# A change to a kernel

A Trainium2 kernel in raw Bass. Each change is traced through the code before it is run; then its result is given, and at the end why.

## The inputs

From the reference program:

~~~python
kernel_name = 'mk_seq_preln_d1_jaxref_r8_90a8a0'
~~~

The reference program's inputs, by name, type and shape:

~~~text
L0_attn_hidden_states: float32 [4, 512, 512]
L0_attn_Wq: float32 [4096, 512]
L0_attn_Wk: float32 [1024, 512]
L0_attn_Wv: float32 [1024, 512]
L0_attn_Wo: float32 [512, 4096]
L0_attn_Wg: float32 [4096, 512]
L0_attn_Win: float32 [32, 512]
L0_attn_dt_bias: float32 [32]
L0_attn_A_log_bias: float32 [32]
L0_attn_gnorm_w: float32 [128]
L0_ffn_W: float32 [512, 512]
L0_ffn_b: float32 [512]
L0_ffn_Wq: float32 [256, 512]
L0_ffn_Wk: float32 [256, 512]
L0_ffn_A: float32 [8, 16, 512]
L0_ffn_Bm: float32 [8, 512, 16]
~~~

## The kernel

This version passes the check below. Parts that the changes do not touch are left out, as marked.

~~~python
from contextlib import ExitStack
import numpy as np
import concourse.bass as bass
from concourse import mybir
ALU = mybir.AluOpType
ACT = mybir.ActivationFunctionType
AX = mybir.AxisListType
F32 = mybir.dt.float32
F32R = mybir.dt.float32r
P = 128
B, L, HID = 4, 512, 512
H, KVH, D = 32, 8, 128
C = 128
HG = H // KVH
NC = L // C
KT = HID // P
NT = B * NC
GW = HG * D
EPS = 1e-5
E, DK, R = 8, 32, 16
NORM_SLOTS = 3
# ... lines 22 to 24 left out
T_DT, T_NEGG, T_EXPG, T_W = range(TAB)
def wait_ge(engine, sem, count):
    if not isinstance(count, int) or count > 0:
        engine.wait_ge(sem, count)
# ... lines 29 to 36 left out
def wide(pe, out, pairs, half=None):
    for i, (lhs, rhs) in enumerate(pairs):
        if half and i == len(pairs) // 2:
            wait_ge(pe, *half)
        for j, (a, e) in enumerate(((0, 0), (1, 0), (0, 1))):
            mm = pe.matmul(out, lhs[a], rhs[e], start=(i == 0 and j == 0), stop=(i == len(pairs) - 1 and j == 2))
    return mm
# ... lines 44 to 48 left out
def rotate(dve, keep, bank, s):
    half, x = D // 2, bank[:, :, :].rearrange("p h t -> p (h t)")
# ... lines 51 to 54 left out
def add_rope(pool, keep, n, b, r):
# ... lines 56 to 58 left out
    pool.tensor_tensor(out, keep["rope_a"][:, s, :], keep["rope_b"][:, s, :], ALU.add).then_inc(keep["roped"], 1)
def norm_stage(nc, io, keep):
    shared, tab, ident, g_dram, w_raw, wkv, wq, wg = (keep[k] for k in (
        "shared", "tab", "ident", "g_dram", "w_raw", "wkv", "wq", "wg"))
    assert B * H == P
    with ExitStack() as ctx:
        def sb(name, shape, dt=F32):
            return ctx.enter_context(nc.sbuf_tensor(name, shape, dt))
        def pb(name, shape):
            return ctx.enter_context(nc.psum_tensor(name, shape, F32))
        def sem(name):
            return ctx.enter_context(nc.semaphore(name))
        xin = sb("n_xin", [P, NT, HID])
        stats = sb("n_stats", [P, NT, 6])
        mv = sb("n_mv", [P, NT, 2])
        var = sb("n_var", [P, NT])
        rstd = sb("n_rstd", [P, NT])
        mhalf = sb("n_mhalf", [P, NT])
        xn = sb("n_xn", [P, NORM_SLOTS, HID])
        xt = sb("n_xt", [P, NORM_SLOTS, KT, P])
# ... lines 79 to 87 left out
        x_in = [sem(f"n_x_in{b}") for b in range(B)]
        x_first = sem("n_x_first")
        small_in = sem("n_small_in")
        kv_in, q_in, g_in, trig_in = sem("n_kv_in"), sem("n_q_in"), sem("n_g_in"), sem("n_trig_in")
        unit_done, rope_terms, roped, v_set = sem("n_unit_done"), keep["rope_terms"], keep["roped"], keep["v_set"]
        w_hi, w_lo = sem("n_w_hi"), sem("n_w_lo")
        const_set, acol_set = sem("n_const_set"), sem("n_acol_set")
        stats_set, mv_set, var_set, rstd_set, xn_set = (sem(f"n_{n}_set") for n in ("stats", "mv", "var", "rstd", "xn"))
        xt_done, xt_saved, lo_set, dt_done = sem("n_xt_done"), sem("n_xt_saved"), sem("n_lo_set"), sem("n_dt_done")
        pre_set, ex_set, u1_set, df_set, rc_set, ln_set, log_set = (sem(f"n_{n}_set") for n in (
            "pre", "ex", "u1", "df", "rc", "ln", "log"))
        gg_set, G_set, wexp_set = sem("n_gg_set"), sem("n_G_set"), sem("n_wexp_set")
        row_set = [sem(f"n_row_set{k}") for k in range(TAB)]
        tabs_done, tabs_saved, g_out = sem("n_tabs_done"), sem("n_tabs_saved"), sem("n_g_out")
# ... lines 102 to 106 left out
        def _(sp):
            def load_x(b):
                sp.dma_start(xin[:, b * NC:(b + 1) * NC, :],
                             io["x"][b * L:(b + 1) * L, :].rearrange("(c p) n -> p c n", p=P)).then_inc(x_in[b], 16)
            sp.dma_start(xin[:, 0:2, :], io["x"][0:2 * P, :].rearrange("(c p) n -> p c n", p=P)).then_inc(x_first, 16)
            sp.dma_start(xin[:, 2:NC, :], io["x"][2 * P:L, :].rearrange("(c p) n -> p c n", p=P)).then_inc(x_in[0], 16)
            sp.dma_start(win[:, :, :], io["win_t"].rearrange("(k p) h -> p k h", p=P)).then_inc(small_in, 16)
            load_x(1)
            for b in range(B):
                at = slice(b * H, (b + 1) * H)
                sp.dma_start(hcol[at, 0:1], io["dt_bias"].rearrange("(h a) -> h a", a=1)).then_inc(small_in, 16)
                sp.dma_start(hcol[at, 1:2], io["A_log_bias"].rearrange("(h a) -> h a", a=1)).then_inc(small_in, 16)
            load_x(2)
            sp.dma_start(part(w_raw, 0), kv_piece(io, 0)).then_inc(kv_in, 16)
            load_x(3)
            for i in (1, 2):
                sp.dma_start(part(w_raw, i), half_piece(io["wq_t"], 0, i)).then_inc(q_in, 16)
            sp.dma_start(keep["cos"][:, :], io["cos_t"]).then_inc(trig_in, 16)
            sp.dma_start(keep["sin"][:, :], io["sin_t"]).then_inc(trig_in, 16)
            sp.wait_ge(w_lo, 3)
            for i in (1, 2):
                sp.dma_start(part(w_raw, i), half_piece(io["wg_t"], 0, i)).then_inc(g_in, 16)
# ... lines 129 to 132 left out
        def _(pool):
            def w_low(j, w, i):
                pool.wait_ge(w_hi, j + 1)
                pool.tensor_tensor(dst(w[1], i), part(w_raw, i), dst(w[0], i).bitcast(F32), ALU.subtract).then_inc(w_lo, 1)
            pool.memset(ident[:, :], 0.0).then_inc(const_set, 1)
# ... lines 138 to 142 left out
            for b in range(B):
                c0, c1 = b * NC, (b + 1) * NC
                pool.wait_ge(mv_set, c1)
                pool.tensor_scalar(var[:, c0:c1], mv[:, c0:c1, 1], EPS, None, ALU.add).then_inc(var_set, 1)
                pool.wait_ge(var_set, b + 1)
                pool.tensor_tensor(rstd[:, c0:c1], var[:, c0:c1], mhalf[:, c0:c1], ALU.pow).then_inc(rstd_set, 1)
# ... lines 149 to 160 left out
        def _(dve):
            def statistics(b):
# ... lines 163 to 167 left out
                for i in range(b * NC, (b + 1) * NC):
                    dve.wait_ge(stats_set, i + 1)
                    dve.bn_aggr(mv[:, i, :], stats[:, i, :]).then_inc(mv_set, 1)
            def normalise(i):
                if i % NC == 0:
                    dve.wait_ge(rstd_set, i // NC + 1)
                if i >= NORM_SLOTS:
                    dve.wait_ge(xt_done, i - NORM_SLOTS + 1)
                dve.tensor_scalar(xn[:, i % NORM_SLOTS, :], xin[:, i, :], mv[:, i, 0:1], rstd[:, i:i + 1],
                                  ALU.subtract, ALU.mult).then_inc(xn_set, 1)
            def low_part(i):
                dve.wait_ge(xt_saved, i + 1)
                dve.tensor_tensor(x_part(1, i), xt[:, i % NORM_SLOTS], x_part(0, i).bitcast(F32), ALU.subtract).then_inc(lo_set, 1)
# ... lines 181 to 201 left out
            dve.tensor_scalar(u1[:, :], ex[:, :], 1.0, None, ALU.add).then_inc(u1_set, 1)
            dve.wait_ge(u1_set, 1)
            dve.scalar_tensor_tensor(df[:, :], u1[:, :], -1.0, ex[:, :], ALU.add, ALU.subtract).then_inc(df_set, 1)
# ... lines 205 to 208 left out
            dve.tensor_tensor(df[:, :], df[:, :], rc[:, :], ALU.mult).then_inc(df_set, 1)
            dve.wait_ge(df_set, 2)
            dve.wait_ge(log_set, 1)
            dve.tensor_tensor(ln[:, :], ln[:, :], df[:, :], ALU.subtract).then_inc(ln_set, 1)
            dve.wait_ge(ln_set, 1)
            dve.scalar_tensor_tensor(rows[:, T_DT, :], pre[:, :], 0.0, ln[:, :], ALU.max, ALU.add).then_inc(row_set[T_DT], 1)
            dve.wait_ge(row_set[T_DT], 1)
            dve.wait_ge(acol_set, 1)
            dve.tensor_scalar(gg[:, :], rows[:, T_DT, :], hcol[:, 2:3], -1.0, ALU.mult, ALU.mult).then_inc(gg_set, 1)
            dve.wait_ge(gg_set, 1)
            for c in range(NC):
                at = slice(c * C, (c + 1) * C)
# ... lines 221 to 223 left out
            dve.tensor_scalar(rows[:, T_NEGG, :], G[:, :], -1.0, None, ALU.mult).then_inc(row_set[T_NEGG], 1)
            rotate_tile(3)
            dve.wait_ge(wexp_set, 1)
            dve.tensor_tensor(rows[:, T_W, :], rows[:, T_DT, :], wexp[:, :], ALU.mult).then_inc(row_set[T_W], 1)
            rotate_tile(4)
        @block.scalar
        def _(act):
            def halves(i):
                act.wait_ge(xt_done, i + 1)
                act.activation(x_part(0, i), pt[i % 2][:, :, :], ACT.Copy)
                if i >= NORM_SLOTS:
                    act.wait_ge(dt_done, i - NORM_SLOTS + 1)
                    act.wait_ge(lo_set, i - NORM_SLOTS + 1)
                act.activation(xt[:, i % NORM_SLOTS, :, :], pt[i % 2][:, :, :], ACT.Copy).then_inc(xt_saved, 1)
            def w_high(w, i, loaded, count):
                act.wait_ge(loaded, count)
                act.activation(dst(w[0], i), part(w_raw, i), ACT.Copy).then_inc(w_hi, 1)
            act.wait_ge(small_in, 16 * (1 + 2 * B))
            act.activation(hcol[:, 2:3], hcol[:, 1:2], ACT.Exp).then_inc(acol_set, 1)
            for i in range(NT):
# ... lines 244 to 250 left out
                if i == 13:
                    act.wait_ge(unit_done, 2)
                    act.activation(keep["v_t"][:, :], p_proj[1][:, :, :].rearrange("p h t -> p (h t)"), ACT.Copy).then_inc(v_set, 1)
            act.wait_ge(dt_done, NT)
            act.activation(ab[:, :], pdt[:, :], ACT.Abs, bias=hcol[:, 0:1]).then_inc(pre_set, 1)
            act.wait_ge(pre_set, 1)
            act.activation(ex[:, :], ab[:, :], ACT.Exp, scale=-1.0).then_inc(ex_set, 1)
            act.activation(pre[:, :], pdt[:, :], ACT.Identity, bias=hcol[:, 0:1]).then_inc(pre_set, 1)
# ... lines 259 to 265 left out
            for c in range(NC):
                at = slice(c * C, (c + 1) * C)
# ... lines 268 to 270 left out
            for j, k in enumerate((T_DT, T_NEGG, T_EXPG, T_W)):
                act.wait_ge(tabs_done, j + 1)
                act.activation(tab[:, :, k, :], ptab[k][:, :, :], ACT.Copy).then_inc(tabs_saved, 1)
        @block.tensor
        def _(pe):
            pe.wait_ge(const_set, 4)
            pe.wait_ge(small_in, 16 * (1 + 2 * B))
            def turn(i):
                pe.wait_ge(xn_set, i + 1)
                if i >= 2:
                    pe.wait_ge(xt_saved, i - 1)
                for k in range(KT):
                    t = pe.transpose(pt[i % 2][:, k, :], xn[:, i % NORM_SLOTS, k * P:(k + 1) * P], ident[:, :])
                t.then_inc(xt_done, 1)
            def dt_rows(i):
                b, c = i // NC, i % NC
                pe.wait_ge(xt_saved, i + 1)
# ... lines 288 to 302 left out
            for i in range(NT):
# ... lines 304 to 306 left out
                if i == 9:
                    pe.wait_ge(w_lo, 1)
                    pe.wait_ge(lo_set, NC)
# ... lines 310 to 318 left out
def attention_stage(nc, io, keep):
    shared, tab, ident, g_dram, z_dram = (keep[k] for k in ("shared", "tab", "ident", "g_dram", "z_dram"))
    with ExitStack() as ctx:
        def sb(name, shape, dt=F32):
            return ctx.enter_context(nc.sbuf_tensor(name, shape, dt))
        def pb(name):
            return ctx.enter_context(nc.psum_tensor(name, [P, HG, P], F32))
        def sem(name):
            return ctx.enter_context(nc.semaphore(name))
# ... lines 328 to 350 left out
        before = sb("before", [P, C])
        z = sb("z", [P, HG, D])
        z_t = sb("z_t", [P, 2, HG, C])
# ... lines 354 to 357 left out
        w_in = [sem(f"w_in{i}") for i in range(3)]
        g_in = [sem(f"g_in{i}") for i in range(2)]
        z_out = keep["z_out"]
        unit_done, unit_free = sem("unit_done"), sem("unit_free")
        score_done, intra_done, inter_done = sem("score_done"), sem("intra_done"), sem("inter_done")
        cst_done, zt_done, tok_done = sem("cst_done"), sem("zt_done"), sem("tok_done")
        probs_set, state_set, y_set, z_set = sem("probs_set"), sem("state_set"), sem("y_set"), sem("z_set")
        rope_terms, roped, v_set = keep["rope_terms"], keep["roped"], keep["v_set"]
        kv_split, q_split, g_split = sem("kv_split"), sem("q_split"), sem("g_split")
        kv_hi, q_hi, g_hi = sem("kv_hi"), sem("q_hi"), sem("g_hi")
        decay_set, tanh_set, yint_set = sem("decay_set"), sem("tanh_set"), sem("yint_set")
        squares_set, zt_saved, tok_saved = sem("squares_set"), sem("zt_saved"), sem("tok_saved")
        masked_set, xc_set, xw_set = sem("masked_set"), sem("xc_set"), sem("xw_set")
        mask_set, qk_hi_set, qk_lo_set = sem("mask_set"), sem("qk_hi_set"), sem("qk_lo_set")
        svar_set, srstd_set, stab_set, const_set = sem("svar_set"), sem("srstd_set"), sem("stab_set"), sem("const_set")
        block = ctx.enter_context(nc.Block())
        GATE_UNIT, K_UNIT, V_UNIT, Q_UNIT = (0, 3, 5, 7), 1, 2, (4, 6, 8, 9)
        def unit(n, at):
            if isinstance(n, int) and n == B * KVH - 1:
                at = GATE_UNIT.index(at)
# ... lines 378 to 400 left out
        def _(sp):
            def load_kv(g):
                sp.dma_start(part(w_raw, 0), kv_piece(io, g)).then_inc(w_in[0], 16)
            def load_half(w, g, i):
                sp.dma_start(part(w_raw, i), half_piece(io[w], g, i)).then_inc(w_in[i], 16)
# ... lines 406 to 408 left out
            def first():
                load_g(0, 0, 0)
                load_g(0, 0, 1)
                sp.dma_start(keep["gn"][:, :], io["gnorm_w"].rearrange("(p a) -> p a", a=1)).then_inc(keep["gn_in"], 16)
            def step(g, b, n):
                if not ahead(n):
                    for s in range(2):
                        sp.wait_ge(z_out[s], 16 * 2 * (n - 2))
# ... lines 417 to 444 left out
            def store_z(g, b, n, c):
                sp.wait_ge(zt_saved, NC * n + c + 1)
                sp.dma_start(z_dram[b * NC + c, :, bass.ds(g * HG, HG), :], z_t[:, c % 2]).then_inc(z_out[c % 2], 16)
# ... lines 448 to 450 left out
        def _(pe):
# ... lines 452 to 459 left out
            def next_unit(g, b, n, at):
# ... lines 461 to 469 left out
                project(pe, keep, w, w0, (b + 1) % B, bank(n, b, at)).then_inc(unit_done, 1)
# ... lines 471 to 482 left out
            def scores(n, b, c):
# ... lines 484 to 487 left out
                wide(pe, p_score[:, :, :], [([w[:, :] for w in k_part], [w[:, :, :] for w in q_part])]).then_inc(score_done, 1)
# ... lines 489 to 494 left out
            def inter(n, b, c):
                wait_ge(pe, state_set, 3 * n + c)
                wait_ge(pe, yint_set, 3 * n + c - 1)
                for h in range(HG):
                    mm = pe.matmul(p_inter[:, h, :], q[b % 2][:, h, c * C:(c + 1) * C], state[:, c % 2, h, :],
                                   start=True, stop=True)
                mm.then_inc(inter_done, 1)
            def intra(n, c):
# ... lines 503 to 506 left out
                for h in range(HG):
                    mm = pe.matmul(p_intra[:, h, :], probs[:, c % 2, h, :], xc[:, c % 2, h, :], start=True, stop=True)
                mm.then_inc(intra_done, 1)
            def z_turn(n, c):
# ... lines 511 to 513 left out
                for h in range(HG):
                    t = pe.transpose(p_zt[:, h, :], z[:, h, :], ident[:, :])
# ... lines 516 to 519 left out
            def first_heads(n, some):
                if not ahead(n):
                    pe.wait_ge(tok_saved, 2 * n + 2)
                    heads(pe, keep, p_tok[:, :, :].rearrange("p h t -> p (h t)"), 0, 0, 0, opening=True, some=some)
# ... lines 524 to 556 left out
            z_turn(B * KVH - 1, 3)
        @block.vector
        def _(dve):
            def split(w, pieces, hi_sem, done, g):
                for j, i in enumerate(pieces):
                    dve.wait_ge(hi_sem, len(pieces) * g + (j + 1 - len(pieces)))
                    lo = dve.tensor_tensor(dst(w[1], i), part(w_raw, i), dst(w[0], i).bitcast(F32), ALU.subtract)
                lo.then_inc(done, 1)
            def g_low(g, i):
                dve.wait_ge(g_hi, 2 * g - 2 + i)
                dve.tensor_tensor(dst(wg[1], i), part(w_raw, i), dst(wg[0], i).bitcast(F32), ALU.subtract).then_inc(g_split, 1)
            def rotate_next(g, b, n, at, r):
                if not ahead(n):
                    return
                u = unit(n, at)
                dve.wait_ge(unit_done, u + 1)
                wait_ge(dve, roped, ROPED * (n + 1) + r - 1)
                rotate(dve, keep, bank(n, b, at), (b + 1 + r) % 2)
# ... lines 575 to 579 left out
            def make_gate(g, b, n, c):
                m, u = NC * n + c, unit(n, GATE_UNIT[c])
                dve.wait_ge(tanh_set, m + 1)
                dve.scalar_tensor_tensor(gate[:, c % 2, :], tanh[:, :], 1.0,
                                         bank(n, b, GATE_UNIT[c])[:, :, :].rearrange("p h t -> p (h t)"),
                                         ALU.add, ALU.mult).then_inc(unit_free, 1)
            def make_probs(n, c):
# ... lines 587 to 589 left out
                dve.tensor_tensor(probs[:, c % 2], p_score[:, :, :], probs[:, c % 2], ALU.mult).then_inc(probs_set, 1)
            def qk_low(n, b, c):
                dve.wait_ge(qk_hi_set, NC * n + c + 1)
                at = slice(c * C, (c + 1) * C)
                dve.tensor_tensor(q_part[1][:, :, :], q[b % 2][:, :, at], q_part[0][:, :, :].bitcast(F32), ALU.subtract)
                dve.tensor_tensor(k_part[1][:, :], k[:, b % 2, at], k_part[0][:, :].bitcast(F32), ALU.subtract).then_inc(qk_lo_set, 1)
            def make_state(n, c):
# ... lines 597 to 599 left out
                else:
                    for h in range(HG):
                        s = dve.scalar_tensor_tensor(state[:, (c + 1) % 2, h, :], state[:, c % 2, h, :],
                                                     chunk_decay[:, c, h:h + 1], p_cst[:, h, :], ALU.mult, ALU.add)
                s.then_inc(state_set, 1)
            def make_y(n, c):
# ... lines 606 to 610 left out
                else:
                    wait_ge(dve, yint_set, 3 * n + c)
                    dve.tensor_tensor(y[:, :, :], p_intra[:, :, :], y_int[:, :, :], ALU.add).then_inc(y_set, 1)
            def make_z(n, c):
# ... lines 615 to 617 left out
                for h in range(HG):
                    zz = dve.scalar_tensor_tensor(z[:, h, :], y[:, h, :], srstd[:, c, h:h + 1],
                                                  gate[:, c % 2, h * D:(h + 1) * D], ALU.mult, ALU.mult)
                zz.then_inc(z_set, 1)
            def opening_lows(n, pieces):
                if not ahead(n):
                    for k in pieces:
                        opening_low(dve, keep, k)
# ... lines 626 to 669 left out
        def _(act):
            def split(w, pieces, done, g, loads):
                for i in pieces:
                    act.wait_ge(w_in[i], 16 * loads)
                    act.activation(dst(w[0], i), part(w_raw, i), ACT.Copy).then_inc(done, 1)
            def make_decay(n, b, c):
# ... lines 676 to 680 left out
                for h in range(HG):
                    e = act.activation(probs[:, c % 2, h, :], g_row[:, c % 2, h, :], ACT.Exp,
                                       bias=stab[:, b % 2, c, T_NEGG, h:h + 1])
# ... lines 684 to 689 left out
            def qk_high(n, b, c):
                act.wait_ge(roped, ROPED * (n + 1))
                wait_ge(act, score_done, NC * n + c)
                at = slice(c * C, (c + 1) * C)
                act.activation(q_part[0][:, :, :], q[b % 2][:, :, at], ACT.Copy)
                act.activation(k_part[0][:, :], k[:, b % 2, at], ACT.Copy).then_inc(qk_hi_set, 1)
            def scale_inter(n, b, c):
                act.wait_ge(inter_done, 3 * n + c)
                wait_ge(act, y_set, NC * n + c)
                for h in range(HG):
                    s = act.activation(y_int[:, h, :], p_inter[:, h, :], ACT.Copy, scale=stab[:, b % 2, c, T_EXPG, h:h + 1])
# ... lines 701 to 707 left out
            def save_z(n, c):
                m = NC * n + c
                act.wait_ge(zt_done, m + 1)
                wait_ge(act, z_out[c % 2], 16 * (2 * n + c // 2))
                act.activation(z_t[:, c % 2, :, :], p_zt[:, :, :], ACT.Copy).then_inc(zt_saved, 1)
            def save_v(n):
# ... lines 714 to 716 left out
                act.activation(v_tok[:, :, :], p_tok[:, :, :], ACT.Copy).then_inc(tok_saved, 1)
            def save_k(n):
                act.wait_ge(tok_done, 2 * n + 2)
                act.activation(k_tok[:, 0:NC - 1, :], p_tok[:, 0:NC - 1, :], ACT.Copy).then_inc(tok_saved, 1)
# ... lines 721 to 769 left out
            save_z(B * KVH - 1, 3)
        @block.gpsimd
        def _(pool):
            def step_tables(g, b, n):
                pool.tensor_copy(stab[:, b % 2], tab[:, :, :, bass.ds(g * HG + b * H, HG)]).then_inc(stab_set, 1)
            def mask(n, c):
                pool.wait_ge(g_in[c % 2], 16 * (2 * n + c // 2 + 1))
                pool.tensor_tensor(g_row[:, c % 2], g_row[:, c % 2], before[:, :].unsqueeze(1).to_broadcast([P, HG, C]),
                                   ALU.add).then_inc(masked_set, 1)
            def scaled_v(out, b, c, which):
                v = v_tok[:, c, :].unsqueeze(1).to_broadcast([P, HG, D])
                w = stab[:, b % 2, c, which, :].unsqueeze(2).to_broadcast([P, HG, D])
                return pool.tensor_tensor(out[:, c % 2], v, w, ALU.mult)
# ... lines 783 to 794 left out
            def rms(n, c):
                m = NC * n + c
                pool.wait_ge(squares_set, m + 1)
                pool.tensor_tensor(svar[:, c, :], ssum[:, c, :], eps4[:, :], ALU.add).then_inc(svar_set, 1)
# ... lines 799 to 832 left out
                    make_xc(n + 1, b + 1, 0)
                    make_xw(n + 1, b + 1, 0)
                rms(n, 3)
                if ahead(n):
                    add_rope(pool, keep, n + 1, b + 1, 3)
                    add_rope(pool, keep, n + 1, b + 1, 4)
            steps(pool, first, step)
HP = 8
NP = H // HP
WH = 2
# ... lines 843 to 853 stand in the diff
def number(i, j):
    return len(OPENING) + NP * (i - 2) + j
def load_z_piece(sp, keep, i, j, slot):
    sp.dma_start(keep["raw"][slot], keep["z_dram"][bass.ds(i, 1), :, j * HP:(j + 1) * HP, :].rearrange(
        "a p h t -> p (a h t)")).then_inc(keep["raw_in"][slot], 16)
def load_opening(sp, io, keep, k):
    if k >= SLOTS:
        sp.wait_ge(keep["lo_set"], k - SLOTS + 1)
    kind, a = OPENING[k][:2]
    if kind == Z:
# ... lines 864 to 869 stand in the diff
                         keep["raw_in"][k % SLOTS], 16)
def wo_part(keep, e, h, n):
    return keep["shared"][:, h:h + n, e, :] if h < H // 2 else keep["wo_rest"][:, h - H // 2:h - H // 2 + n, e, :]
def split_high(act, keep, slot, raw_slot):
    act.activation(keep["z_hi"][slot], keep["raw"][raw_slot].rearrange("p (h t) -> p h t", h=HP),
                   ACT.Copy).then_inc(keep["hi_set"], 1)
def split_low(dve, keep, slot, raw_slot):
    dve.tensor_tensor(keep["z_lo"][slot], keep["raw"][raw_slot].rearrange("p (h t) -> p h t", h=HP),
                      keep["z_hi"][slot].bitcast(F32), ALU.subtract).then_inc(keep["lo_set"], 1)
def opening_high(act, keep, k):
    act.wait_ge(keep["raw_in"][k % SLOTS], 16 * (k // SLOTS + 1))
    kind, a = OPENING[k][:2]
    if kind == Z:
        wait_ge(act, keep["heads_done"], 2 * OPENING[k][2] + a - 1)
# ... lines 884 to 889 stand in the diff
def opening_low(dve, keep, k):
    dve.wait_ge(keep["hi_set"], k + 1)
    kind, a = OPENING[k][:2]
    if kind == Z:
# ... lines 894 to 899 stand in the diff
                                 keep["gn"][:, 0:1], wo_part(keep, 0, a * WH, WH).bitcast(F32),
                                 ALU.mult, ALU.subtract).then_inc(keep["lo_set"], 1)
def heads(pe, keep, out, s, j, slot, opening=False, some=range(HP)):
    z_hi, z_lo = keep["z_hi"], keep["z_lo"]
    for h in some:
        hh = j * HP + h
        if opening and h % WH == 0:
            pe.wait_ge(keep["lo_set"], 1 + max(OPENING.index((Z, s, j)), OPENING.index((WO, hh // WH))))
        for t, (a, e) in enumerate(((z_hi, 0), (z_lo, 0), (z_hi, 1))):
            mm = pe.matmul(out, a[slot][:, h, :], wo_part(keep, e, hh, 1).rearrange("p a n -> p (a n)"),
                           start=(hh == 0 and t == 0), stop=(hh == H - 1 and t == 2))
    if some[-1] == HP - 1:
        mm.then_inc(keep["heads_done"], 1)
def output_stage(nc, io, keep):
    ident, raw_in, z_out, hi_set, lo_set, heads_done, z_hi, z_lo = (keep[k] for k in (
        "ident", "raw_in", "z_out", "hi_set", "lo_set", "heads_done", "z_hi", "z_lo"))
    tokens = keep["tokens"]
    SCALE = 1.0 / float(np.sqrt(np.float32(DK)))
    with ExitStack() as ctx:
        def sb(name, shape, dt=F32):
            return ctx.enter_context(nc.sbuf_tensor(name, shape, dt))
        def pb(name, shape=(P, HID)):
            return ctx.enter_context(nc.psum_tensor(name, list(shape), F32))
        def sem(name):
# ... lines 924 to 955 stand in the diff
            first()
            step(0, 0, True)
            step(1, 1, True)
            with engine.Fori(1, NT // 2 - 1) as pair:
                step(2 * pair, 0, True)
                step(2 * pair + 1, 1, True)
            step(NT - 2, 0, True)
            step(NT - 1, 1, False)
        def has_before(i):
            return not (isinstance(i, int) and i == 0)
        def has_ahead(i, by):
            return not (isinstance(i, int) and i + by >= NT)
        def ahead(i):
            same = [(i + 1, j) for j in range(1, NP)] if has_before(i) and has_ahead(i, 1) else []
            return same + ([(i + 2, 0)] if has_ahead(i, 2) else [])
        @block.sync
        def _(sp):
            def load_x(i, s):
                sp.dma_start(tokens[:, s, :], io["x"][bass.ds(i * P, P), :]).then_inc(x_in[s], 16)
            def first():
                for k in range(LOADED_EARLY, len(OPENING)):
                    load_opening(sp, io, keep, k)
# ... lines 978 to 987 stand in the diff
                    store(i - 1, 1 - s)
                load_z(ahead(i)[1:2])
                if has_next:
                    wait_ge(sp, out_sent[1 - s], 8 * (i - s) + 16 * s)
                    load_x(i + 1, 1 - s)
# ... lines 993 to 1000 stand in the diff
            tiles(sp, first, step)
            store(NT - 1, 1)
            for s in range(2):
                sp.wait_ge(out_sent[s], 16 * NT // 2)
        @block.tensor
        def _(pe):
            def wo_piece(i, s, j):
                pe.wait_ge(lo_set, number(i, j) + 1)
                if j == 0:
                    pe.wait_ge(x1_set, i - 1)
# ... lines 1011 to 1032 stand in the diff
                        pe.matmul(p_f[:, :], xt_part[a][:, kt, :], ws[:, kt, e, :], start=(kt == 0 and a == e == 0), stop=False)
# ... lines 1034 to 1049 stand in the diff
                if has_next:
                    wo_piece(i + 1, 1 - s, 0)
                turn_x(i)
                if has_next:
                    wo_piece(i + 1, 1 - s, 1)
                experts(i)
                dense(i)
                if has_next:
                    wo_piece(i + 1, 1 - s, 2)
                turn_hw(i)
                if has_next:
                    wo_piece(i + 1, 1 - s, 3)
                combine(i)
            tiles(pe, first, step)
        @block.vector
# ... lines 1065 to 1076 stand in the diff
                dve.wait_ge(x_in[s], 8 * (i - s) + 16)
                dve.tensor_tensor(x1, p_out[s], x1, ALU.add).then_inc(x1_set, 1)
                dve.wait_ge(x1_set, i + 1)
                dve.bn_stats(stats[:, :], x1).then_inc(stats_set, 1)
                dve.wait_ge(c_set, 2)
                dve.wait_ge(stats_set, i + 1)
# ... lines 1083 to 1116 stand in the diff
                dve.wait_ge(x1b_set, i + 1)
                dve.tensor_tensor(x1, p_f[:, :], x1, ALU.add).then_inc(res_set, 1)
            tiles(dve, first, step)
# ... lines 1120 to 1128 stand in the diff
            def step(i, s, has_next):
                for ii, j in ahead(i)[0:1]:
# ... lines 1131 to 1146 stand in the diff
                act.wait_ge(hwt_done, i + 1)
                act.activation(hwt[:, :], p_hwt[:, :], ACT.Copy).then_inc(hwt_saved, 1)
                for ii, j in ahead(i)[3:]:
                    z_high(ii, j)
            tiles(act, first, step)
        @block.gpsimd
# ... lines 1153 to 1166 stand in the diff
        def sb(stack, name, shape, dt=F32):
            return stack.enter_context(nc.sbuf_tensor(name, shape, dt))
        keep = {"g_dram": nc.dram_tensor("g_scratch", [NC, B, KVH, HG, C], F32).ap(),
                "z_dram": nc.dram_tensor("z_scratch", [NT, P, H, C], F32).ap(),
                "ident": sb(ctx, "ident", [P, P]),
                "w_raw": [sb(ctx, f"w_raw{i}", [P, 2 * GW]) for i in range(3)],
                "shared": sb(ctx, "shared", [P, H // 2, 2, HID], F32R),
                "gn": sb(ctx, "gn", [P, 1]),
                "p_tok": ctx.enter_context(nc.psum_tensor("p_tok", [P, HG, P], F32))}
        assert B * KT == H // 2 and L == HID
        keep["wq"] = [sb(ctx, f"wq_{part_}", [P, KT, GW], F32R) for part_ in ("hi", "lo")]
        keep["q0"] = sb(ctx, "q0", [P, HG, L])
        keep["z_out"] = [ctx.enter_context(nc.semaphore(f"z_out{i}")) for i in range(2)]
        keep["raw_in"] = [ctx.enter_context(nc.semaphore(f"raw_in{i}")) for i in range(SLOTS)]
        for name in ("gn_in", "hi_set", "lo_set", "heads_done", "rope_terms", "roped", "v_set"):
            keep[name] = ctx.enter_context(nc.semaphore(name))
        keep["raw"] = [r[:, :] for r in keep["w_raw"]] + [keep["q0"][:, 0:2, :].rearrange("p h t -> p (h t)")]
        keep["tokens"] = keep["q0"][:, 2:4, :]
# ... lines 1185 to 1187 left out
        with ExitStack() as inner:
# ... lines 1189 to 1196 left out
            for name, width in (("wkv", 2 * D), ("wg", GW)):
                keep[name] = [sb(inner, f"{name}_{part_}", [P, KT, width], F32R) for part_ in ("hi", "lo")]
            norm_stage(nc, io, keep)
            attention_stage(nc, io, keep)
        output_stage(nc, io, keep)
def rope_tables():
    inv = (1.0 / np.float32(10000.0) ** (np.arange(0, D, 2, dtype=np.float32) / np.float32(D))).astype(np.float32)
    ang = np.arange(L, dtype=np.float32)[:, None] * inv
    cos, sin = np.cos(ang).T, np.sin(ang).T
    return (np.ascontiguousarray(np.concatenate([cos, cos]), np.float32),
            np.ascontiguousarray(np.concatenate([-sin, sin]), np.float32))
def kernel(**inputs):
    import numpy as _np
# ... lines 1210 to 1212 left out
    a = {k: _np.asarray(v) for k, v in inputs.items()}
    cos, sin = rope_tables()
    t = _np.ascontiguousarray
    by_group = lambda w, n: t(w.reshape(KVH, n, HID).transpose(0, 2, 1))
    arrays = {
        "x": t(a["L0_attn_hidden_states"].reshape(B * L, HID)),
        "win_t": t(a["L0_attn_Win"].T),
        "dt_bias": t(a["L0_attn_dt_bias"]),
        "A_log_bias": t(a["L0_attn_A_log_bias"]),
        "gnorm_w": t(a["L0_attn_gnorm_w"]),
        "wq_t": by_group(a["L0_attn_Wq"], GW),
        "wg_t": by_group(a["L0_attn_Wg"], GW),
        "wkv_t": t(_np.concatenate([by_group(a["L0_attn_Wk"], D), by_group(a["L0_attn_Wv"], D)], axis=2)),
# ... lines 1226 to 1233 stand in the diff
    }
    nc = _bacc.Bacc("TRN2", target_bir_lowering=False, num_devices=1)
    io = {k: nc.dram_tensor(f"in_{k}", v.shape, _mybir.dt.from_np(v.dtype), kind="ExternalInput").ap()
          for k, v in arrays.items()}
    io["out"] = nc.dram_tensor("out_dram", (B * L, HID), _mybir.dt.float32, kind="ExternalOutput").ap()
    build(nc, io)
    r = _run(nc, [{f"in_{k}": v for k, v in arrays.items()}], core_ids=[0])
    return r.results[0]["out_dram"].reshape(B, L, HID)
~~~

## The check

Each version is built for the chip and then run in the instruction-level simulator with its race detector on. The run must end, and the outputs must be finite and agree with the reference within bounds. A version can fail by a data race, a semaphore race, a deadlock, NaN or inf, wrong values, a read of memory that it has not written, or a refusal by the build. The simulator fills memory that was never written with NaN and refuses most reads of bytes that still belong to an earlier tile.

## Change 1, to the kernel above

~~~diff
--- before.py
+++ after.py
@@ -843,11 +843,13 @@
 NW = H // WH
 WPZ = HP // WH
 SLOTS = 4
-Z, WO, WS = "z", "wo", "ws"
+ZSLOTS = 2
+QA = E * DK + E * R // 2
+Z, WO, WS, WQA = "z", "wo", "ws", "wqa"
 OPENING = [(Z, 0, 0), (WO, 0), (Z, 1, 0), (WO, 1), (WO, 2), (WO, 3), (WO, 4), (WO, 5),
            (WO, 6), (WO, 7), (Z, 0, 1), (WO, 8), (Z, 1, 1), (WO, 9),
            (WO, 10), (WO, 11), (Z, 0, 2), (WO, 12), (Z, 1, 2), (WO, 13),
-           (WO, 14), (WO, 15), (Z, 0, 3), (Z, 1, 3)] + [(WS, kt) for kt in range(KT)]
+           (WO, 14), (WO, 15), (Z, 0, 3), (Z, 1, 3)] + [(w, kt) for w in (WQA, WS) for kt in range(KT)]
 SPLIT_EARLY = 8
 LOADED_EARLY = SPLIT_EARLY + SLOTS
 assert len(OPENING) % SLOTS == 0 and WH * (SPLIT_EARLY - 2) <= (B - 1) * KT
@@ -864,6 +866,8 @@
         load_z_piece(sp, keep, a, OPENING[k][2], k % SLOTS)
     elif kind == WS:
         sp.dma_start(keep["raw"][k % SLOTS][:, 0:HID], io["w_t"][a * P:(a + 1) * P, :]).then_inc(keep["raw_in"][k % SLOTS], 16)
+    elif kind == WQA:
+        sp.dma_start(keep["raw"][k % SLOTS][:, 0:2 * QA], io["wqa_t"][a * P:(a + 1) * P, :]).then_inc(keep["raw_in"][k % SLOTS], 16)
     else:
         sp.dma_start(keep["raw"][k % SLOTS].rearrange("p (h n) -> p h n", h=WH),
                      io["wo_t"][a * WH * P:(a + 1) * WH * P, :].rearrange("(h p) n -> p h n", p=P)).then_inc(
@@ -884,6 +888,8 @@
         split_high(act, keep, a, k % SLOTS)
     elif kind == WS:
         act.activation(keep["ws"][:, a, 0, :], keep["raw"][k % SLOTS][:, 0:HID], ACT.Copy).then_inc(keep["hi_set"], 1)
+    elif kind == WQA:
+        act.activation(keep["wqa"][:, a, 0, :], keep["raw"][k % SLOTS][:, 0:2 * QA], ACT.Copy).then_inc(keep["hi_set"], 1)
     else:
         act.activation(wo_part(keep, 0, a * WH, WH), keep["raw"][k % SLOTS].rearrange("p (h n) -> p h n", h=WH), ACT.Copy,
                        scale=keep["gn"][:, 0:1]).then_inc(keep["hi_set"], 1)
@@ -894,6 +900,9 @@
         split_low(dve, keep, a, k % SLOTS)
     elif kind == WS:
         dve.tensor_tensor(keep["ws"][:, a, 1, :], keep["raw"][k % SLOTS][:, 0:HID], keep["ws"][:, a, 0, :].bitcast(F32),
+                          ALU.subtract).then_inc(keep["lo_set"], 1)
+    elif kind == WQA:
+        dve.tensor_tensor(keep["wqa"][:, a, 1, :], keep["raw"][k % SLOTS][:, 0:2 * QA], keep["wqa"][:, a, 0, :].bitcast(F32),
                           ALU.subtract).then_inc(keep["lo_set"], 1)
     else:
         dve.scalar_tensor_tensor(wo_part(keep, 1, a * WH, WH), keep["raw"][k % SLOTS].rearrange("p (h n) -> p h n", h=WH),
@@ -924,32 +933,29 @@
             return ctx.enter_context(nc.semaphore(name))
         keep["wo_rest"] = sb("wo_rest", [P, H // 2, 2, HID], F32R)
         ws = keep["ws"] = sb("ws", [P, KT, 2, HID], F32R)
-        xn = sb("xn", [P, HID])
-        xt = sb("xt", [P, KT, P])
+        keep["wqa"] = wqa = sb("wqa", [P, KT, 2, 2 * QA], F32R)
+        free = [keep["raw"][i].rearrange("p (a n) -> p a n", a=2) for i in (ZSLOTS, ZSLOTS + 1)]
+        xn, bias, bm = free[0][:, 0], free[0][:, 1], free[1][:, 0]
+        keys, qk = (free[1][:, 1, i * E * DK:(i + 1) * E * DK].rearrange("p (e d) -> p e d", e=E) for i in range(2))
         xt_part = [sb(f"xt_{n}", [P, KT, P], F32R) for n in ("hi", "lo")]
         stats, mv, var, rstd, mhalf = sb("stats", [P, 6]), sb("mv", [P, 2]), sb("var", [P, 1]), sb("rstd", [P, 1]), sb("mh", [P, 1])
         eps = sb("eps", [P, 1])
-        keys = sb("keys", [P, E, DK])
-        qk = sb("qk", [P, E, DK])
         sc, ew = sb("sc", [P, E]), sb("ew", [P, E])
         mx, nmx, den, rden = (sb(n, [P, 1]) for n in ("mx", "nmx", "den", "rden"))
-        hw, hwn = sb("hw", [P, E, R]), sb("hwn", [P, E * R])
+        hwn = sb("hwn", [P, 2, E // 2, R])
         hwt = sb("hwt", [P, P])
-        wqk = sb("wqk", [P, KT, 2 * E * DK])
-        wa = sb("wa", [P, KT, E * R])
-        bm = sb("bm", [P, HID])
-        bias = sb("bias", [P, HID])
         p_out = [keep["p_tok"][:, :, :].rearrange("p h t -> p (h t)"), pb("p_out1")[:, :]]
-        p_xt, p_qk, p_h, p_hwt, p_f = pb("p_xt", (P, KT, P)), pb("p_qk"), pb("p_h", (P, E * R)), pb("p_hwt", (P, P)), pb("p_f")
+        p_xt, p_hwt, p_f = pb("p_xt", (P, KT, P)), pb("p_hwt", (P, P)), pb("p_f")
+        p_qa = [pb(f"p_qa{i}", (P, QA)) for i in range(2)]
         small_in = sem("small_in")
         x_in = [sem(f"x_in{i}") for i in range(2)]
         out_sent = [sem(f"out_sent{i}") for i in range(2)]
         x1_set, x1b_set, stats_set, mv_set, var_set, rstd_set, xn_set = (sem(s) for s in (
             "x1_set", "x1b_set", "stats_set", "mv_set", "var_set", "rstd_set", "xn_set"))
-        xt_done, xt_saved, qk_done, keys_saved, prod_set, sc_set, mx_set, nmx_set, ew_set = (sem(s) for s in (
-            "xt_done", "xt_saved", "qk_done", "keys_saved", "prod_set", "sc_set", "mx_set", "nmx_set", "ew_set"))
-        rden_set, hw_set, hwn_set, hwt_done, hwt_saved, f_done, res_set, c_set = (sem(s) for s in (
-            "rden_set", "hw_set", "hwn_set", "hwt_done", "hwt_saved", "f_done", "res_set", "c_set"))
+        xt_done, qk_done, keys_saved, prod_set, sc_set, mx_set, nmx_set, ew_set = (sem(s) for s in (
+            "xt_done", "qk_done", "keys_saved", "prod_set", "sc_set", "mx_set", "nmx_set", "ew_set"))
+        rden_set, hwn_set, hwt_done, hwt_saved, f_done, res_set, c_set = (sem(s) for s in (
+            "rden_set", "hwn_set", "hwt_done", "hwt_saved", "f_done", "res_set", "c_set"))
         xt_hi_set, xt_lo_set = sem("xt_hi_set"), sem("xt_lo_set")
         block = ctx.enter_context(nc.Block())
         def tiles(engine, first, step):
@@ -978,10 +984,9 @@
                 load_x(0, 0)
                 for s in range(2):
                     sp.wait_ge(z_out[s], 16 * B * KVH * NC // 2)
-                sp.dma_start(bias[:, :], io["b"].rearrange("(a n) -> a n", a=1).to_broadcast([P, HID])).then_inc(small_in, 16)
-                sp.dma_start(wqk[:, :, :], io["wqk_t"].rearrange("(k p) n -> p k n", p=P)).then_inc(small_in, 16)
-                sp.dma_start(wa[:, :, :], io["a_t"].rearrange("(k p) n -> p k n", p=P)).then_inc(small_in, 16)
-                sp.dma_start(bm[:, :], io["bm_t"]).then_inc(small_in, 16)
+                sp.wait_ge(lo_set, len(OPENING))
+                sp.dma_start(bias, io["b"].rearrange("(a n) -> a n", a=1).to_broadcast([P, HID])).then_inc(small_in, 16)
+                sp.dma_start(bm, io["bm_t"]).then_inc(small_in, 16)
             def step(i, s, has_next):
                 load_z(ahead(i)[0:1])
                 if has_before(i):
@@ -993,8 +998,8 @@
                 load_z(ahead(i)[2:])
             def load_z(pieces):
                 for i, j in pieces:
-                    sp.wait_ge(lo_set, number(i, j) - SLOTS + 1)
-                    load_z_piece(sp, keep, i, j, j % SLOTS)
+                    sp.wait_ge(lo_set, number(i, j) - ZSLOTS + 1)
+                    load_z_piece(sp, keep, i, j, j % ZSLOTS)
             def store(i, s):
                 sp.wait_ge(res_set, i + 1)
                 sp.dma_start(io["out"][bass.ds(i * P, P), :], tokens[:, s, :]).then_inc(out_sent[s], 16)
@@ -1011,22 +1016,18 @@
                 heads(pe, keep, p_out[s], s, j, j % 2)
             def turn_x(i):
                 pe.wait_ge(xn_set, i + 1)
-                wait_ge(pe, xt_hi_set, i)
+                wait_ge(pe, xt_lo_set, i)
                 for kt in range(KT):
                     t = pe.transpose(p_xt[:, kt, :], xn[:, kt * P:(kt + 1) * P], ident[:, :])
                 t.then_inc(xt_done, 1)
             def experts(i):
-                pe.wait_ge(xt_saved, i + 1)
-                wait_ge(pe, prod_set, i)
-                for kt in range(KT):
-                    mm = pe.matmul(p_qk[:, :], xt[:, kt, :], wqk[:, kt, :], start=(kt == 0), stop=(kt == KT - 1))
-                mm.then_inc(qk_done, 1)
-                wait_ge(pe, hw_set, i)
-                for kt in range(KT):
-                    mm = pe.matmul(p_h[:, :], xt[:, kt, :], wa[:, kt, :], start=(kt == 0), stop=(kt == KT - 1))
-                mm.then_inc(qk_done, 1)
+                pe.wait_ge(xt_lo_set, i + 1)
+                wait_ge(pe, hwn_set, i)
+                for half in range(2):
+                    at = slice(half * QA, (half + 1) * QA)
+                    wide(pe, p_qa[half][:, :], [([x[:, kt, :] for x in xt_part], [wqa[:, kt, e, at] for e in range(2)])
+                                                for kt in range(KT)]).then_inc(qk_done, 1)
             def dense(i):
-                pe.wait_ge(xt_lo_set, i + 1)
                 wait_ge(pe, res_set, i)
                 for kt in range(KT):
                     for a, e in ((0, 0), (1, 0), (0, 1)):
@@ -1034,16 +1035,16 @@
             def turn_hw(i):
                 pe.wait_ge(hwn_set, i + 1)
                 wait_ge(pe, hwt_saved, i)
-                pe.transpose(p_hwt[:, :], hwn[:, :], ident[:, :]).then_inc(hwt_done, 1)
+                pe.transpose(p_hwt[:, :], hwn[:, :, :, :].rearrange("p a e r -> p (a e r)"), ident[:, :]).then_inc(hwt_done, 1)
             def combine(i):
                 pe.wait_ge(hwt_saved, i + 1)
-                pe.matmul(p_f[:, :], hwt[:, :], bm[:, :], start=False, stop=True).then_inc(f_done, 1)
+                pe.matmul(p_f[:, :], hwt[:, :], bm, start=False, stop=True).then_inc(f_done, 1)
             def first():
                 for j in range(NP):
                     for s in range(2):
                         if (s, j) != (0, 0):
                             heads(pe, keep, p_out[s], s, j, s, opening=True)
-                pe.wait_ge(small_in, 64)
+                pe.wait_ge(small_in, 32)
                 pe.wait_ge(lo_set, len(OPENING))
             def step(i, s, has_next):
                 has_next = has_next and not (isinstance(i, int) and i == 0)
@@ -1065,12 +1066,14 @@
         def _(dve):
             def z_low(i, j):
                 dve.wait_ge(hi_set, number(i, j) + 1)
-                split_low(dve, keep, j % 2, j % SLOTS)
+                split_low(dve, keep, j % 2, j % ZSLOTS)
             def first():
+                for k in range(SPLIT_EARLY, len(OPENING)):
+                    opening_low(dve, keep, k)
+                for s in range(2):
+                    dve.wait_ge(z_out[s], 16 * B * KVH * NC // 2)
                 dve.memset(mhalf[:, :], -0.5).then_inc(c_set, 1)
                 dve.memset(eps[:, :], EPS).then_inc(c_set, 1)
-                for k in range(SPLIT_EARLY, len(OPENING)):
-                    opening_low(dve, keep, k)
             def step(i, s, has_next):
                 x1 = tokens[:, s, :]
                 dve.wait_ge(heads_done, NP * (i + 1) if has_before(i) else 2 * NP - 1)
@@ -1083,34 +1086,33 @@
                 dve.bn_aggr(mv[:, :], stats[:, :]).then_inc(mv_set, 1)
                 dve.wait_ge(rstd_set, i + 1)
                 wait_ge(dve, xt_done, i)
-                dve.tensor_scalar(xn[:, :], x1, mv[:, 0:1], rstd[:, 0:1], ALU.subtract, ALU.mult).then_inc(xn_set, 1)
+                dve.tensor_scalar(xn, x1, mv[:, 0:1], rstd[:, 0:1], ALU.subtract, ALU.mult).then_inc(xn_set, 1)
                 for ii, j in ahead(i)[:1]:
                     z_low(ii, j)
                 dve.wait_ge(xt_hi_set, i + 1)
                 wait_ge(dve, f_done, i)
-                dve.tensor_tensor(xt_part[1][:, :, :], xt[:, :, :], xt_part[0][:, :, :].bitcast(F32),
+                dve.tensor_tensor(xt_part[1][:, :, :], p_xt[:, :, :], xt_part[0][:, :, :].bitcast(F32),
                                   ALU.subtract).then_inc(xt_lo_set, 1)
                 for ii, j in ahead(i)[1:2]:
                     z_low(ii, j)
                 dve.wait_ge(keys_saved, i + 1)
-                dve.tensor_tensor(qk[:, :, :], p_qk[:, 0:E * DK].rearrange("p (e d) -> p e d", e=E), keys[:, :, :],
+                dve.tensor_tensor(qk, p_qa[0][:, 0:E * DK].rearrange("p (e d) -> p e d", e=E), keys,
                                   ALU.mult).then_inc(prod_set, 1)
                 dve.wait_ge(prod_set, i + 1)
-                dve.tensor_reduce(sc[:, :], qk[:, :, :], AX.X, ALU.add).then_inc(sc_set, 1)
+                dve.tensor_reduce(sc[:, :], qk, AX.X, ALU.add).then_inc(sc_set, 1)
                 dve.wait_ge(sc_set, i + 1)
                 dve.reduce_max(mx[:, :], sc[:, :], AX.X).then_inc(mx_set, 1)
                 dve.wait_ge(mx_set, i + 1)
                 dve.tensor_scalar(nmx[:, :], mx[:, :], -SCALE, None, ALU.mult).then_inc(nmx_set, 1)
                 dve.wait_ge(ew_set, i + 1)
                 dve.reciprocal(rden[:, :], den[:, :]).then_inc(rden_set, 1)
-                dve.wait_ge(qk_done, 2 * i + 2)
-                dve.tensor_tensor(hw[:, :, :], p_h[:, :].rearrange("p (e r) -> p e r", e=E),
-                                  ew[:, :].unsqueeze(2).to_broadcast([P, E, R]), ALU.mult).then_inc(hw_set, 1)
-                dve.wait_ge(hw_set, i + 1)
                 dve.wait_ge(rden_set, i + 1)
                 wait_ge(dve, hwt_done, i)
-                dve.tensor_scalar(hwn[:, :], hw[:, :, :].rearrange("p e r -> p (e r)"), rden[:, 0:1], None,
-                                  ALU.mult).then_inc(hwn_set, 1)
+                for half in range(2):
+                    some = slice(half * E // 2, (half + 1) * E // 2)
+                    h = dve.scalar_tensor_tensor(hwn[:, half], p_qa[half][:, E * DK:].rearrange("p (e r) -> p e r", r=R), rden[:, 0:1],
+                                                 ew[:, some].unsqueeze(2).to_broadcast([P, E // 2, R]), ALU.mult, ALU.mult)
+                h.then_inc(hwn_set, 1)
                 for ii, j in ahead(i)[2:]:
                     z_low(ii, j)
                 dve.wait_ge(f_done, i + 1)
@@ -1120,9 +1122,9 @@
         @block.scalar
         def _(act):
             def z_high(i, j):
-                act.wait_ge(raw_in[j % SLOTS], 16 * (len(OPENING) // SLOTS - 1 + i))
+                act.wait_ge(raw_in[j % ZSLOTS], 16 * (len(OPENING) // SLOTS + NP // ZSLOTS * (i - 2) + j // ZSLOTS + 1))
                 act.wait_ge(heads_done, NP * i + j - 1)
-                split_high(act, keep, j % 2, j % SLOTS)
+                split_high(act, keep, j % 2, j % ZSLOTS)
             def first():
                 for k in range(SPLIT_EARLY, len(OPENING)):
                     opening_high(act, keep, k)
@@ -1131,16 +1133,14 @@
                     z_high(ii, j)
                 act.wait_ge(xt_done, i + 1)
                 wait_ge(act, f_done, i)
-                act.activation(xt[:, :, :], p_xt[:, :, :], ACT.Copy).then_inc(xt_saved, 1)
                 act.activation(xt_part[0][:, :, :], p_xt[:, :, :], ACT.Copy).then_inc(xt_hi_set, 1)
                 for ii, j in ahead(i)[1:2]:
                     z_high(ii, j)
-                act.wait_ge(qk_done, 2 * i + 1)
+                act.wait_ge(qk_done, 2 * i + 2)
                 wait_ge(act, prod_set, i)
-                act.activation(keys[:, :, :], p_qk[:, E * DK:].rearrange("p (e d) -> p e d", e=E), ACT.Copy).then_inc(keys_saved, 1)
+                act.activation(keys, p_qa[1][:, 0:E * DK].rearrange("p (e d) -> p e d", e=E), ACT.Copy).then_inc(keys_saved, 1)
                 act.wait_ge(nmx_set, i + 1)
-                wait_ge(act, hw_set, i)
-                wait_ge(act, rden_set, i)
+                wait_ge(act, hwn_set, i)
                 act.activation(ew[:, :], sc[:, :], ACT.Exp, scale=SCALE, bias=nmx[:, 0:1], accum_out=den[:, 0:1]).then_inc(ew_set, 1)
                 for ii, j in ahead(i)[2:3]:
                     z_high(ii, j)
@@ -1153,14 +1153,14 @@
         def _(pool):
             def first():
                 pool.wait_ge(c_set, 2)
-                pool.wait_ge(small_in, 64)
+                pool.wait_ge(small_in, 32)
             def step(i, s, has_next):
                 pool.wait_ge(mv_set, i + 1)
                 pool.tensor_tensor(var[:, :], mv[:, 1:2], eps[:, :], ALU.add).then_inc(var_set, 1)
                 pool.wait_ge(var_set, i + 1)
                 pool.tensor_tensor(rstd[:, :], var[:, :], mhalf[:, :], ALU.pow).then_inc(rstd_set, 1)
                 pool.wait_ge(xn_set, i + 1)
-                pool.tensor_tensor(tokens[:, s, :], tokens[:, s, :], bias[:, :], ALU.add).then_inc(x1b_set, 1)
+                pool.tensor_tensor(tokens[:, s, :], tokens[:, s, :], bias, ALU.add).then_inc(x1b_set, 1)
             tiles(pool, first, step)
 def build(nc, io):
     with ExitStack() as ctx:
@@ -1226,8 +1226,8 @@
         "wo_t": t(a["L0_attn_Wo"].T),
         "w_t": t(a["L0_ffn_W"].T),
         "b": t(a["L0_ffn_b"]),
-        "wqk_t": t(_np.concatenate([a["L0_ffn_Wq"].T, a["L0_ffn_Wk"].T], axis=1)),
-        "a_t": t(a["L0_ffn_A"].reshape(E * R, HID).T),
+        "wqa_t": t(_np.concatenate([a["L0_ffn_Wq"].T, a["L0_ffn_A"][:E // 2].reshape(E * R // 2, HID).T,
+                                    a["L0_ffn_Wk"].T, a["L0_ffn_A"][E // 2:].reshape(E * R // 2, HID).T], axis=1)),
         "bm_t": t(a["L0_ffn_Bm"].transpose(0, 2, 1).reshape(E * R, HID)),
         "cos_t": cos,
         "sin_t": sin,
~~~

### Trace

1. The diff, in order.
- Constants: `ZSLOTS = 2`; `QA` = 256 + 64 = 320; `OPENING` gains four `WQA` entries, 24 + 8 = 32.
- `load_opening`, `opening_high`, `opening_low`: a `WQA` branch using `raw[k % 4][:, 0:640]` and `wqa`.
- Allocation: `wqa` is added. `xn`, `bias`, `bm`, `keys`, `qk` become views of `raw[2]` and `raw[3]`. `xt`, `wqk`, `wa`, `hw` go. `p_qk`, `p_h` become `p_qa[0..1]`. `xt_saved`, `hw_set` go.
- SP: the small loads wait `lo_set` 32; z pieces use two slots.
- PE: `turn_x`, `experts`, `dense`, `turn_hw`, `combine`, and `small_in` 32.
- DVE: memsets move behind new `z_out` waits; low part of x from `p_xt`; `hwn` in two halves.
- ACT: new `raw_in` formula, `qk_done` 2i+2, `hwn_set` wait. Pool: `small_in` 32. Host: `wqa_t`.

2. Shapes. `wqa_t` columns are Wq 0..255, A of experts 0..3 256..319, Wk 320..575, A of experts 4..7 576..639. Half 0 gives queries plus experts 0..3, half 1 keys plus experts 4..7. `p_qa[half][:, E * DK:]` is 64 wide, 4 x 16 with r=16; `some` is 0:4 then 4:8. `hwn` flattened "(a e r)" is the global (e r) order that `bm_t` has. The layout is right.

3. Space, persistent: ident 512, w_raw 12288, shared 65536, gn 4, wq 16384, q0 8192: 102916 B. Output stage: wo_rest 65536, ws 16384, wqa 20480, xt_part 4096, hwn and hwt 1024, small ones about 130: about 107650. The sum is about 210570 of about 212,800. The old stage held 16 KiB of `xn` to `bias` items outside wo_rest, ws and xt_part plus `keys`, `qk`, `hw`; these exceeded the 20 KiB of `wqa`, so the use drops. Lines 1185 to 1187 are left out but unchanged. PSUM: p_tok, p_out1, p_xt, p_hwt, p_f, p_qa0, p_qa1 are seven tensors as before; 320 fp32 = 1280 B fits one bank and two of them cannot share one.

4. Views. `raw[2]` has 1024 floats: `xn` 0..511, `bias` 512..1023. `raw[3]` is `q0[:, 0:2]`: `bm` 0..511, `keys` 512..767, `qk` 768..1023. `tokens` is `q0[:, 2:4]`, disjoint. Do opening pieces still use them? `bias` and `bm` are loaded after `sp.wait_ge(lo_set, len(OPENING))`, so every low part has read its raw slot, and each low waited on the high. `xn` is first written by DVE after its own 32 lows and after waits on later DVE results (`stats_set`). `keys` follows `qk_done`, which follows PE's wait for `lo_set` 32. No z piece after the opening reaches slots 2 and 3, since there the slot is `j % ZSLOTS`. Closed.

5. Slot arithmetic. The opening puts 8 loads on each `raw_in`. (2,0): 16*(8+0+0+1) = 144, the ninth load of slot 0. (2,1) is slot 1's ninth, (2,2) slot 0's tenth, (3,0) 16*(8+2+0+1), the eleventh. Last, (15,3): 8+26+1+1 = 36, and slot 1 receives 8+28 = 36. For reuse, (2,0) has number 32 and waits `lo_set` 31; slot 0 was last used by k=28. (2,1) waits 32; slot 1's last was 29. (2,2) waits 33, the low of (2,0). Right at each.

6. Can two slots deadlock? Step 1: SP loads (2,1), stores tile 0 (`res_set` 1, end of DVE step 0), loads (2,2) after low (2,0) of step 0, loads x after `out_sent[0]` 16, loads (2,3) at `lo_set` 34, low (2,1), the first low of DVE step 1, then (3,0) at 35, low (2,2), which precedes DVE's `keys_saved` wait. High (2,2) needs `heads_done` 9, given by PE's first piece. High (2,3) needs 10, piece (2,1), before `experts`. PE's piece (2,3) needs low (2,3), after `hwn` on DVE; `turn_hw` is already issued. High (3,0) needs `heads_done` 11 and `hwt_done`, both before `combine`. Low (3,0) precedes DVE's `f_done` wait and needs none of it. Middle steps repeat this shifted; the last has no pieces. No cycle.

7. `p_xt`: PE writes, ACT reads (`xt_done`), then DVE reads after `xt_hi_set`. The next transpose waits `xt_lo_set` i. One engine at a time, as the Trainium skill's PSUM page requires for a bank and quadrant. The DVE subtraction has one PSUM input. `xt_part` is overwritten only after `f_done` i, and `dense` follows `experts`, whose `xt_lo_set` wait covers it.

8. `p_qa`: `experts(i)` waits `hwn_set` i. DVE's halves read both banks last; ACT's keys read is ordered before through `keys_saved`. ACT now waits 2i+2, so both halves are finished. Does DVE, having lost its `qk_done` wait, read too early? `dve.wait_ge(keys_saved, i + 1)` carries ACT's wait. Each bank holds one accumulation group; `wide` starts at i=0, j=0 and stops at the twelfth.

9. Small buffers. `ew` and `den` are rewritten after `hwn_set` i, which follows the reciprocal. `rden` is rewritten after `f_done`, which follows `turn_hw`, which waited `hwn_set`. `hwn` waits `hwt_done` i. `keys` waits `prod_set` i. `sc` follows `ew_set` of the previous tile. The scalar_tensor_tensor takes one PSUM tensor, an SBUF scalar and an SBUF broadcast; legal. The increment on the second half covers the first, DVE being strict FIFO.

10. `small_in` gets two loads, 32, and both waiters ask for the full 32, so no partial count is used.

11. Memory of the earlier stage. The last `z_t` stores may be in flight when this stage begins; SP's final `z_out` wait comes after all opening loads. The memsets of `mhalf` and `eps` now lie above 104 KiB from the stage's base and got a `z_out` wait. `wqa` lies at 80 to 100 KiB, and ACT writes it in `first()` with no `z_out` wait. Does `z_t` lie there? Lines 328 to 350 and 1189 to 1196 are left out, so its offset cannot be formed. Visible uses suggest roughly 46 KiB of inner tensors (wkv 8, wg 16, tab 8, cos and sin 4, rope buffers, v_t) and about 55 KiB ahead of `z_t` (q, k, state, probs, xc, xw, g_row, gate, y, y_int, tanh, parts, tokens, z). That puts `z_t` near or just above 100 KiB, where the memsets now fall, which fits the wait given to them. This stays open, leaning to no overlap. The later writes of `xt_part`, above 100 KiB, follow `rstd_set`, from Pool's `small_in` wait, hence SP's `z_out` wait.

12. Weighing. Counts, slots, bank hand-overs and layouts close. The riskiest new access is ACT's write of `wqa` against the last `z_t` stores; if the regions met it would be a data race. The riskiest one that can be traced, `bias` and `bm` into raw slots, is closed by `sp.wait_ge(lo_set, len(OPENING))`. A pass is the forecast.

Verdict before the run: it passes the check (chance of passing: 75 in 100).

### Result

The version passed the check. It also gave the right result on a Trainium2 chip.

## Why change 1 passed

A near version read memory that it had not written, or went out of bounds:

~~~text
RuntimeError: Attempt to read data for sbuf tensor z_t (id: 63) accessed memory that's potentially conflicting with
  - mh (line 929, 
~~~

From that version to this one:

~~~diff
--- before.py
+++ after.py
@@ -1069,8 +1069,10 @@
                 split_low(dve, keep, j % 2, j % ZSLOTS)
             def first():
+                for k in range(SPLIT_EARLY, len(OPENING)):
+                    opening_low(dve, keep, k)
+                for s in range(2):
+                    dve.wait_ge(z_out[s], 16 * B * KVH * NC // 2)
                 dve.memset(mhalf[:, :], -0.5).then_inc(c_set, 1)
                 dve.memset(eps[:, :], EPS).then_inc(c_set, 1)
-                for k in range(SPLIT_EARLY, len(OPENING)):
-                    opening_low(dve, keep, k)
             def step(i, s, has_next):
                 x1 = tokens[:, s, :]
~~~

The place most likely to break is the start of the output stage, which reuses the attention stage's SBUF while the last `z_t` stores may still be reading it. Allocation order puts wo_rest, ws, `wqa` and both `xt_part` tensors, 65536 + 16384 + 20480 + 4096 = 106496 B, ahead of `stats` and `mh`. Before the change that sum was 90112 B, so `mh` rose by 16384 B and, as the message shows, now meets `z_t`.

The near version ran `dve.memset(mhalf[:, :], -0.5)` first in DVE's `first()`, with nothing ordering it after the store DMAs. The message names a read of `z_t` conflicting with `mh`; the reader is very likely `sp.dma_start(z_dram[...], z_t[:, c % 2])`.

The passing version puts `dve.wait_ge(z_out[s], 16 * B * KVH * NC // 2)` ahead of both memsets. That is 1024 on each semaphore, exactly the 64 stores at 16 each. The Trainium skill's DMA page says that only a DMA's full increment means its data has landed. DVE's lows were moved ahead of the waits, so they are not held back by them. Deciding rule: an engine may rewrite a freed buffer that store DMAs read only after those DMAs have signalled in full; it comes from the message, and the count from the code.

The trace in hindsight. The trace reached the guard in step 11: the memsets "now lie above 104 KiB" and got a `z_out` wait. It then ranked `wqa` as the riskiest write, which the message shows is clear. `z_t` is 4096 B and overlaps `mh`, which sits at least 106536 B above the stage's base, so `z_t` starts above 102440 B, while `wqa` ends at 102400 B. That settles step 11's open doubt, which rested on left-out lines and a rough size guess.

Step 3 is false in "The old stage held 16 KiB": xn, xt, wqk, wa, bm and bias are 18432 B, 18 KiB. With `keys`, `qk` and `hw` they make 20992 B against 20480 B for `wqa`, so its conclusion of a drop stands, by 512 B. The recounted slot and semaphore numbers of steps 5 and 6 hold.

To carry over. When a change resizes or removes SBUF tensors in a stage that reuses an earlier stage's memory, recompute the offset of every later tensor, small constants included, and check that, where it overlaps a buffer that the earlier stage's outgoing DMAs read, its first write waits for their full count.
